# A change to a kernel

A Trainium2 kernel in Tile for eight cores. Each change is traced through the code before it is run; then its result is given, and at the end why.

## The inputs

From the reference program:

~~~python
kernel_name = 'mk_xattn_ffn_d1_seqx_r8_7a9b1c'
~~~

The reference program's inputs, by name, type and shape, before any split over the cores:

~~~text
x: bfloat16 [8, 56, 128]
ctx_768: bfloat16 [8, 1500, 96]
L0_xattn_w_q: bfloat16 [128, 1024]
L0_xattn_w_k: bfloat16 [96, 1024]
L0_xattn_w_v: bfloat16 [96, 1024]
L0_xattn_w_out: bfloat16 [1024, 128]
L0_xattn_b_out: bfloat16 [128]
L0_ffn_rhs: bfloat16 [128, 128]
~~~

## The kernel

This version passes the check below.

~~~python
from concourse import mybir
from concourse.bass import MemoryType
from concourse.masks import make_identity
BF = mybir.dt.bfloat16
F32 = mybir.dt.float32
I16 = mybir.dt.int16
AF = mybir.ActivationFunctionType
ALU = mybir.AluOpType
AX = mybir.AxisListType
ET = mybir.EngineType
SQ, D, SKV, DC, NH = 56, 128, 1500, 96, 16
KP, KT = 125, 12
NQ = NH * SQ
LN_EPS = 1e-5
FLOOR = 1e-12
FLOOR_D = FLOOR * LN_EPS ** 0.5
MAGIC = 12582912.0
def input_shard_spec():
    b = ("core_a", "core_b", "hbm")
    return {"x": (b, None, None), "ctx_768": (b, None, None)}
def kernel(tc, ins, outs):
    nc = tc.nc
    out = outs[0]
    V, A, P, T = nc.vector, nc.scalar, nc.gpsimd, nc.tensor
    with (
        tc.tile_pool(name="const", bufs=1) as cp,
        tc.tile_pool(name="work", bufs=2) as wp,
        tc.manual_schedule(engines={ET.PE, ET.Activation, ET.DVE, ET.SP}),
    ):
        def ct(shape, dt, name):
            return cp.tile(shape, dt, name=name)
        x_sb = ct([SQ, D], BF, "x_sb")
        wq = ct([D, 2, 512], BF, "wq")
        wk = ct([DC, 2, 512], BF, "wk")
        wv = ct([DC, 1024], BF, "wv")
        wo = ct([128, 8, D], BF, "wo")
        ctx = ct([KP, KT, DC], BF, "ctx")
        rhs = ct([D, D], BF, "rhs")
        bo = ct([1, D], BF, "bo")
        wk_d = ins["L0_xattn_w_k"][:, :].rearrange("d (a n) -> d a n", a=2)
        wq_d = ins["L0_xattn_w_q"][:, :].rearrange("d (a n) -> d a n", a=2)
        ctx_d = ins["ctx_768"][0, :, :].rearrange("(p t) d -> p t d", p=KP)
        S = nc.sync
        S.dma_start(out=x_sb[:], in_=ins["x"][0, :, :])
        S.dma_start(out=wk[:, 0, :], in_=wk_d[:, 0, :])
        S.dma_start(out=wq[:, 0, :], in_=wq_d[:, 0, :])
        for i in range(3):
            S.dma_start(out=ctx[:, 4 * i:4 * i + 4, :], in_=ctx_d[:, 4 * i:4 * i + 4, :])
        S.dma_start(out=wk[:, 1, :], in_=wk_d[:, 1, :])
        S.dma_start(out=wq[:, 1, :], in_=wq_d[:, 1, :])
        S.dma_start(out=wv[:], in_=ins["L0_xattn_w_v"][:, :])
        S.dma_start(out=wo[:], in_=ins["L0_xattn_w_out"][:, :].rearrange("(c p) n -> p c n", p=128))
        S.dma_start(out=rhs[:], in_=ins["L0_ffn_rhs"][:, :])
        S.dma_start(out=bo[:], in_=ins["L0_xattn_b_out"][None, :])
        A.preload_act_table_set("natural_log_exp_and_others")
        wd = ct([128, 128], BF, "wd")
        V.memset(wd[:], 0.0)
        qbd = ct([128, 8, 2, SQ], BF, "qbd")
        V.memset(qbd[:], 0.0)
        wkT = ct([128, 8, 128], BF, "wkT")
        V.memset(wkT[:, :, DC:], 0.0)
        ident = ct([128, 128], BF, "ident")
        make_identity(nc, ident[:])
        eps = ct([128, 1], F32, "eps")
        P.memset(eps[:], LN_EPS)
        onesf = ct([SQ, 128], F32, "onesf")
        P.memset(onesf[:], 1.0)
        ctxT = ct([DC, KT, 128], BF, "ctxT")
        P.memset(ctxT[:, :, KP:], 0.0)
        ctxa = ct([KP, KT, DC + 1], BF, "ctxa")
        P.memset(ctxa[:, :, DC:], 1.0)
        ones = ct([1, 128], BF, "ones")
        P.memset(ones[:], 1.0)
        yT = ct([128, 8, 128], BF, "yT")
        P.memset(yT[:, :, SQ:], 0.0)
        xb = ct([128, D], F32, "xb")
        P.memset(xb[:], 0.0)
        for i in range(3):
            P.tensor_copy(ctxa[:, 4 * i:4 * i + 4, :DC], ctx[:, 4 * i:4 * i + 4, :])
        R = ct([DC, SQ], F32, "R")
        xcT = ct([128, SQ], BF, "xcT")
        qk = ct([DC, NQ], BF, "qk")
        with tc.tile_pool(name="pp", bufs=1, space=MemoryType.PSUM) as pp:
            warm = pp.tile([128, 512], F32, name="warm")
            def dummy(n, w=128):
                for _ in range(n):
                    T.matmul(warm[:, :w], wd[:], wd[:, :w], start=True, stop=True)
            st = ct([SQ, 6], F32, "st1")
            V.bn_stats(st[:], x_sb[:])
            mv = ct([SQ, 2], F32, "mv1")
            V.bn_aggr(mv[:], st[:])
            lv = ct([SQ, 1], F32, "lv1")
            A.activation(lv[:], mv[:, 1:2], AF.Ln, bias=eps[:SQ, :])
            r1 = ct([SQ, 1], F32, "r1")
            A.activation(r1[:], lv[:], AF.Exp, scale=-0.5)
            xc = ct([SQ, D], BF, "xc")
            V.tensor_scalar(xc[:], x_sb[:], mv[:, 0:1], None, ALU.subtract)
            diag = ct([SQ, SQ], F32, "diag")
            dummy(24)
            ps_wk = pp.tile([128, 4, 128], BF, name="ps_wk")
            for c in range(4):
                T.transpose(ps_wk[:, c, :DC], wk[:, 0, c * 128:(c + 1) * 128], ident[:DC, :DC])
            A.activation(wkT[:, 0:4, :DC], ps_wk[:, :, :DC], AF.Copy)
            ps_x = pp.tile([128, SQ], BF, name="ps_x")
            T.transpose(ps_x[:], xc[:], ident[:SQ, :SQ])
            V.tensor_copy(xcT[:], ps_x[:])
            V.tensor_scalar(diag[:], ident[:SQ, :SQ], r1[:], None, ALU.mult)
            dummy(2)
            ps_q = pp.tile([128, 4, SQ], F32, name="ps_q")
            for c in range(4):
                T.matmul(ps_q[:, c, :], wq[:, 0, c * 128:(c + 1) * 128], xcT[:], start=True, stop=True)
            V.tensor_copy(qbd[:64, 0:4, 0, :], ps_q[:64, :, :])
            A.activation(qbd[64:, 0:4, 1, :], ps_q[64:, :, :], AF.Copy)
            ps_r = pp.tile([128, SQ], F32, name="ps_r")
            T.matmul(ps_r[:], onesf[:], diag[:], start=True, stop=True)
            A.activation(R[:], ps_r[:DC, :], AF.Copy)
            ps_c = [pp.tile([DC, 4, 128], BF, name=f"ps_c{i}", tag=("ps_c0" if i != 1 else "ps_c1")) for i in range(3)]
            def ctx_t(i):
                for t in range(4):
                    T.transpose(ps_c[i][:, t, :KP], ctx[:, 4 * i + t, :], ident[:KP, :KP])
            def ctx_cp(i):
                A.activation(ctxT[:, 4 * i:4 * i + 4, :KP], ps_c[i][:, :, :KP], AF.Copy)
            ctx_t(0)
            ctx_cp(0)
            ps_k = pp.tile([128, 4, 2, SQ], F32, name="ps_k")
            for c in range(4):
                T.matmul(ps_k[:, c, :, :], wkT[:, c, :], qbd[:, c, :, :], start=True, stop=True)
            V.tensor_tensor(qk[:, 0:448].rearrange("p (h s) -> p h s", s=SQ), ps_k[:DC, :, :, :].rearrange("p c b s -> p (c b) s"),
                            R[:].unsqueeze(1).to_broadcast([DC, 8, SQ]), op=ALU.mult)
            ctx_t(1)
            ctx_cp(1)
            ctx_t(2)
            ctx_cp(2)
        steps = []
        for g in range(3):
            q0 = 384 * g
            if g < 2:
                for i in range(3):
                    steps.append((g, q0, 384, list(range(4 * i, 4 * i + 4))))
            else:
                steps.append((g, q0, 128, list(range(0, 6))))
                steps.append((g, q0, 128, list(range(6, 12))))
        oT = ct([DC, NQ], BF, "oT")
        rl = ct([128, 7], F32, "rl")
        with (
            tc.tile_pool(name="ps", bufs=2, space=MemoryType.PSUM, reuse_waits="tile") as sp,
            tc.tile_pool(name="pa", bufs=1, space=MemoryType.PSUM, reuse_waits="tile") as pa,
            tc.tile_pool(name="pm", bufs=1, space=MemoryType.PSUM, reuse_waits="tile") as pm,
        ):
            sc_t, pt_t = {}, {}
            def qk_step(s):
                g, q0, w, keys = steps[s]
                if g < 2:
                    sc = sp.tile([128, 1536], F32, name="sc", tag="s")
                    for j, k in enumerate(keys):
                        lo, hi = j * 384, (j + 1) * 384
                        cut = (lo // 512 + 1) * 512
                        for a, b in ((lo, min(hi, cut)), (cut, hi)):
                            if a < b:
                                T.matmul(sc[:, a:b], ctxT[:, k, :], qk[:, q0 + a - lo:q0 + b - lo], start=True, stop=True)
                else:
                    if s == 6:
                        sc = sp.tile([128, 1536], F32, name="sc", tag="s")
                    else:
                        sc = sc_t[6]
                    o = 0 if s == 6 else 768
                    for j, k in enumerate(keys):
                        T.matmul(sc[:, o + j * 128:o + (j + 1) * 128], ctxT[:, k, :], qk[:, q0:q0 + 128], start=True, stop=True)
                sc_t[s] = sc
            def exp_step(s):
                g, q0, w, keys = steps[s]
                n = w * len(keys)
                o = 768 if s == 7 else 0
                pt = wp.tile([128, 1536], BF, name="pt", tag=f"pt{g // 2}")
                A.activation(pt[:, :n], sc_t[s][:, o:o + n], AF.Exp, scale=0.125)
                pt_t[s] = pt
            acc_t = {}
            def av_step(s):
                g, q0, w, keys = steps[s]
                if g not in acc_t:
                    acc_t[g] = pa.tile([128, 3, DC + 1], F32, name="acc", tag="acc")
                nt = w // 128
                for j, k in enumerate(keys):
                    for a in range(nt):
                        T.matmul(acc_t[g][:, a, :], pt_t[s][:KP, j * w + a * 128:j * w + (a + 1) * 128], ctxa[:, k, :],
                                 start=(k == 0 and a == 0), stop=(k == KT - 1), skip_group_check=True)
            on_t = {}
            def norm_step(g):
                nt = 3 if g < 2 else 1
                acc = acc_t[g]
                r = rl[:, 3 * g:3 * g + nt]
                V.reciprocal(r, acc[:, :nt, DC])
                on = wp.tile([128, 3, DC], BF, name="on", tag="on")
                if nt > 1:
                    V.tensor_tensor(on[:, :nt, :], acc[:, :nt, :DC], r.unsqueeze(2).to_broadcast([128, nt, DC]), op=ALU.mult)
                else:
                    V.tensor_scalar(on[:, 0, :], acc[:, 0, :DC], r, None, ALU.mult)
                on_t[g] = on
            def ot_step(g, ps):
                nt = 3 if g < 2 else 1
                for a in range(nt):
                    T.transpose(ps[:DC, a, :], on_t[g][:, a, :], ident[:])
                V.tensor_copy(oT[:, 384 * g:384 * g + 128 * nt], ps[:DC, :nt, :].rearrange("p a b -> p (a b)"))
            def y_step(c0, c1, ps):
                n = c1 - c0
                for c in range(c0, c1):
                    T.matmul(ps[:, c - c0, :], wv[:, c * 128:(c + 1) * 128], oT[:, c * 112:(c + 1) * 112], start=True, stop=True)
                V.tensor_copy(yT[:64, c0:c1, :SQ], ps[:64, :n, :SQ])
            def y_step2(c0, c1, ps, eng):
                n = c1 - c0
                if eng is A:
                    A.activation(yT[64:, c0:c1, :SQ], ps[64:, :n, SQ:], AF.Copy)
                else:
                    V.tensor_copy(yT[64:, c0:c1, :SQ], ps[64:, :n, SQ:])
            qk_step(0)
            exp_step(0)
            qk_step(1)
            exp_step(1)
            ps_wk2 = pm.tile([128, 4, 128], BF, name="ps_wk2", tag="m")
            for c in range(4):
                T.transpose(ps_wk2[:, c, :DC], wk[:, 1, c * 128:(c + 1) * 128], ident[:DC, :DC])
            V.tensor_copy(wkT[:, 4:8, :DC], ps_wk2[:, :, :DC])
            qk_step(2)
            exp_step(2)
            av_step(0)
            ps_q2 = pm.tile([128, 4, SQ], F32, name="ps_q2", tag="m")
            for c in range(4):
                T.matmul(ps_q2[:, c, :], wq[:, 1, c * 128:(c + 1) * 128], xcT[:], start=True, stop=True)
            V.tensor_copy(qbd[:64, 4:8, 0, :], ps_q2[:64, :, :])
            V.tensor_copy(qbd[64:, 4:8, 1, :], ps_q2[64:, :, :])
            av1 = True
            ps_k2 = pm.tile([128, 4, 2, SQ], F32, name="ps_k2", tag="m")
            for c in range(4):
                T.matmul(ps_k2[:, c, :, :], wkT[:, 4 + c, :], qbd[:, 4 + c, :, :], start=True, stop=True)
            V.tensor_tensor(qk[:, 448:896].rearrange("p (h s) -> p h s", s=SQ), ps_k2[:DC, :, :, :].rearrange("p c b s -> p (c b) s"),
                            R[:].unsqueeze(1).to_broadcast([DC, 8, SQ]), op=ALU.mult)
            qk_step(3)
            exp_step(3)
            av_step(1)
            wom = ct([128, 8], F32, "wom")
            woc = ct([128, 8, 130], BF, "woc")
            P.memset(woc[:, :, D:129], 0.0)
            for i in range(4):
                V.tensor_reduce(wom[:, 2 * i:2 * i + 2], wo[:, 2 * i:2 * i + 2, :], axis=AX.X, op=ALU.add)
            V.tensor_scalar(wom[:], wom[:], 1.0 / D, None, ALU.mult)
            V.tensor_copy(woc[:, :, 129], wom[:])
            for c in range(8):
                V.tensor_scalar(woc[:, c, :D], wo[:, c, :], wom[:, c:c + 1], None, ALU.subtract)
            qk_step(4)
            exp_step(4)
            av_step(2)
            norm_step(0)
            qk_step(5)
            exp_step(5)
            av_step(3)
            ps_oA = pm.tile([128, 3, 128], BF, name="ps_oA", tag="m")
            ot_step(0, ps_oA)
            qk_step(6)
            qk_step(7)
            exp_step(6)
            exp_step(7)
            ps_yA = pm.tile([128, 3, 112], F32, name="ps_yA", tag="m")
            y_step(0, 3, ps_yA)
            y_step2(0, 3, ps_yA, V)
            av_step(4)
            ps_rT = pm.tile([D, D], BF, name="ps_rT", tag="m")
            T.transpose(ps_rT[:], rhs[:], ident[:])
            rT = ct([D, D], F32, "rT")
            V.tensor_copy(rT[:], ps_rT[:])
            ram = ct([D, 1], F32, "ram")
            V.tensor_reduce(ram[:], rT[:], axis=AX.X, op=ALU.max, apply_absolute_value=True)
            rsc = ct([D, 1], F32, "rsc")
            V.tensor_scalar(rsc[:], ram[:], FLOOR, 1.0 / 127.0, ALU.max, ALU.mult)
            rinv = ct([D, 1], F32, "rinv")
            V.reciprocal(rinv[:], rsc[:])
            rq = ct([D, D], F32, "rq")
            V.tensor_scalar(rq[:], rT[:], rinv[:], MAGIC, ALU.mult, ALU.add)
            rq2 = ct([D, D], F32, "rq2")
            V.tensor_scalar(rq2[:], rq[:], MAGIC, 127.0, ALU.subtract, ALU.min)
            rs = ct([D, D], F32, "rs")
            V.tensor_scalar(rs[:], rq2[:], -127.0, rsc[:], ALU.max, ALU.mult)
            rhi = ct([D, D], BF, "rhi")
            V.tensor_copy(rhi[:], rs[:])
            rlo = ct([D, D], BF, "rlo")
            V.tensor_sub(rlo[:], rs[:], rhi[:])
            av_step(5)
            norm_step(1)
            tb = sp.tile([128, 1536], F32, name="tb", tag="s")
            att = tb[:, 0:130]
            fw = ct([D, 2, D], BF, "fw")
            ps_fw = pm.tile([D, 2, D], BF, name="ps_fw", tag="m")
            T.transpose(ps_fw[:, 0, :], rhi[:], ident[:])
            T.transpose(ps_fw[:, 1, :], rlo[:], ident[:])
            V.tensor_copy(fw[:], ps_fw[:])
            ps_b = pm.tile([SQ, D], F32, name="ps_b", tag="m")
            T.matmul(ps_b[:], ones[:, :SQ], bo[:], start=True, stop=True)
            V.tensor_add(xb[:SQ, :], ps_b[:], x_sb[:])
            xm = ct([128, 1], F32, "xm")
            V.tensor_reduce(xm[:], xb[:], axis=AX.X, op=ALU.add)
            xa = ct([128, 130], F32, "xa")
            P.memset(xa[:, D:129], FLOOR_D)
            V.tensor_scalar(xa[:, 129:], xm[:], 1.0 / D, None, ALU.mult)
            V.tensor_scalar(xa[:, :D], xb[:], xa[:, 129:], None, ALU.subtract)
            xhi = ct([128, 130], BF, "xhi")
            V.tensor_copy(xhi[:, :130], xa[:])
            xlo = ct([128, 130], BF, "xlo")
            V.tensor_sub(xlo[:, :130], xa[:], xhi[:, :130])
            ps_oB = pm.tile([128, 3, 128], BF, name="ps_oB", tag="m")
            ot_step(1, ps_oB)
            av_step(6)
            ps_yB = pm.tile([128, 3, 112], F32, name="ps_yB", tag="m")
            y_step(3, 6, ps_yB)
            y_step2(3, 6, ps_yB, V)
            T.matmul(att, ident[:], xhi[:, :130], start=True, stop=False, skip_group_check=True)
            T.matmul(att, ident[:], xlo[:, :130], start=False, stop=False, skip_group_check=True)
            for c in range(3):
                T.matmul(att, yT[:, c, :], woc[:, c, :130], start=False, stop=False, skip_group_check=True)
            av_step(7)
            norm_step(2)
            for c in range(3, 6):
                T.matmul(att, yT[:, c, :], woc[:, c, :130], start=False, stop=False, skip_group_check=True)
            ps_oC = pm.tile([128, 1, 128], BF, name="ps_oC", tag="m")
            ot_step(2, ps_oC)
            ps_yC = pm.tile([128, 2, 112], F32, name="ps_yC", tag="m")
            y_step(6, 8, ps_yC)
            y_step2(6, 8, ps_yC, A)
            for c in range(6, 8):
                T.matmul(att, yT[:, c, :], woc[:, c, :130], start=False, stop=(c == 7), skip_group_check=True)
            am = ct([128, 1], F32, "am")
            V.tensor_reduce(am[:], att[:, :129], axis=AX.X, op=ALU.max, apply_absolute_value=True)
            ri = ct([128, 1], F32, "ri")
            V.reciprocal(ri[:], am[:])
            t1 = ct([128, D], I16, "t1")
            V.tensor_scalar(t1[:], att[:, :D], ri[:], 127.0, ALU.mult, ALU.mult)
            mean = ct([128, 1], F32, "mean")
            A.activation(mean[:], att[:, 129:], AF.Copy)
            sqj = ct([128, D], F32, "sqj")
            ssq = ct([128, 1], F32, "ssq")
            A.activation(sqj[:], att[:, :D], AF.Square, accum_out=ssq[:])
            lv2 = ct([128, 1], F32, "lv2")
            A.activation(lv2[:], ssq[:], AF.Ln, bias=eps[:], scale=1.0 / D)
            r2 = ct([128, 1], F32, "r2")
            A.activation(r2[:], lv2[:], AF.Exp, scale=-0.5)
            x2 = ct([128, D], F32, "x2")
            A.activation(x2[:], att[:, :D], AF.Identity, bias=mean[:])
            ps_t = pm.tile([D, 128], BF, name="ps_t", tag="m")
            T.transpose(ps_t[:], t1[:].bitcast(BF), ident[:])
            ls = ct([128, 1], F32, "ls")
            V.tensor_scalar(ls[:], am[:], r2[:], 1.0 / 127.0, ALU.mult, ALU.mult)
            ql = ct([D, 128], BF, "ql")
            V.tensor_scalar(ql[:], ps_t[:].bitcast(I16), 127.0, -127.0, ALU.min, ALU.max)
            ps_f = pm.tile([128, D], F32, name="ps_f", tag="m")
            T.matmul(ps_f[:], ql[:], fw[:, 0, :], start=True, stop=False)
            T.matmul(ps_f[:], ql[:], fw[:, 1, :], start=False, stop=True)
            mine = ct([SQ, D], BF, "mine")
            V.scalar_tensor_tensor(mine[:], ps_f[:SQ, :], ls[:SQ, :], x2[:SQ, :], op0=ALU.mult, op1=ALU.add)
        every = ct([112, 512], BF, "every")
        with tc.collective(replica_groups=[list(range(8))], shared_outs=[every[:]], sems=1) as cc:
            (recv,) = cc.sems
            cc.remote_dma_broadcast_einops(every[:], mine[:], remote_sem=recv, repeat="R (a b) f -> S (R a) (b f)", sizes={"b": 4})
            cc.wait_inc(recv, 16, acquire=[every[:]])
        nc.sync.dma_start(out=out.rearrange("r (a b) f -> (r a) (b f)", b=4), in_=every[:])
~~~

## The check

Each version is built for the chip and then run in the instruction-level simulator with its race detector on. The run must end, and the outputs must be finite and agree with the reference within bounds. A version can fail by a data race, a semaphore race, a deadlock, NaN or inf, wrong values, a read of memory that it has not written, or a refusal by the build. The simulator fills memory that was never written with NaN and refuses most reads of bytes that still belong to an earlier tile. Tile gives a tile its slot at its first write; tiles of one tag take their slots in the order in which the code first writes them, while other ready work may be reordered; a deadlock over slots is found when the kernel is built.

## Change 1, to the kernel above

~~~diff
--- before.py
+++ after.py
@@ -4,6 +4,7 @@
 BF = mybir.dt.bfloat16
 F32 = mybir.dt.float32
 I16 = mybir.dt.int16
+I32 = mybir.dt.int32
 AF = mybir.ActivationFunctionType
 ALU = mybir.AluOpType
 AX = mybir.AxisListType
@@ -15,6 +16,7 @@
 FLOOR = 1e-12
 FLOOR_D = FLOOR * LN_EPS ** 0.5
 MAGIC = 12582912.0
+SAFE = (8.0 * 64.0) ** 2
 def input_shard_spec():
     b = ("core_a", "core_b", "hbm")
     return {"x": (b, None, None), "ctx_768": (b, None, None)}
@@ -22,6 +24,8 @@
     nc = tc.nc
     out = outs[0]
     V, A, P, T = nc.vector, nc.scalar, nc.gpsimd, nc.tensor
+    def nd(later, earlier):
+        tc.declare_no_dep(later.ins, earlier.ins, reason="both only read the bank")
     with (
         tc.tile_pool(name="const", bufs=1) as cp,
         tc.tile_pool(name="work", bufs=2) as wp,
@@ -48,10 +52,10 @@
             S.dma_start(out=ctx[:, 4 * i:4 * i + 4, :], in_=ctx_d[:, 4 * i:4 * i + 4, :])
         S.dma_start(out=wk[:, 1, :], in_=wk_d[:, 1, :])
         S.dma_start(out=wq[:, 1, :], in_=wq_d[:, 1, :])
+        S.dma_start(out=rhs[:], in_=ins["L0_ffn_rhs"][:, :])
+        S.dma_start(out=bo[:], in_=ins["L0_xattn_b_out"][None, :])
         S.dma_start(out=wv[:], in_=ins["L0_xattn_w_v"][:, :])
         S.dma_start(out=wo[:], in_=ins["L0_xattn_w_out"][:, :].rearrange("(c p) n -> p c n", p=128))
-        S.dma_start(out=rhs[:], in_=ins["L0_ffn_rhs"][:, :])
-        S.dma_start(out=bo[:], in_=ins["L0_xattn_b_out"][None, :])
         A.preload_act_table_set("natural_log_exp_and_others")
         wd = ct([128, 128], BF, "wd")
         V.memset(wd[:], 0.0)
@@ -65,26 +69,40 @@
         P.memset(eps[:], LN_EPS)
         onesf = ct([SQ, 128], F32, "onesf")
         P.memset(onesf[:], 1.0)
-        ctxT = ct([DC, KT, 128], BF, "ctxT")
+        ctxT = ct([DC + 1, KT, 128], BF, "ctxT")
         P.memset(ctxT[:, :, KP:], 0.0)
         ctxa = ct([KP, KT, DC + 1], BF, "ctxa")
         P.memset(ctxa[:, :, DC:], 1.0)
         ones = ct([1, 128], BF, "ones")
         P.memset(ones[:], 1.0)
+        onec = ct([128, 1], BF, "onec")
+        P.memset(onec[:], 1.0)
+        for i in range(3):
+            P.tensor_copy(ctxa[:, 4 * i:4 * i + 4, :DC], ctx[:, 4 * i:4 * i + 4, :])
         yT = ct([128, 8, 128], BF, "yT")
         P.memset(yT[:, :, SQ:], 0.0)
         xb = ct([128, D], F32, "xb")
         P.memset(xb[:], 0.0)
-        for i in range(3):
-            P.tensor_copy(ctxa[:, 4 * i:4 * i + 4, :DC], ctx[:, 4 * i:4 * i + 4, :])
+        nm = ct([128, 2, 128], BF, "nm")
+        P.memset(nm[:], 0.0)
+        woc = ct([128, 8, 130], BF, "woc")
+        P.memset(woc[:, :, D:129], 0.0)
+        xa = ct([128, 130], F32, "xa")
+        P.memset(xa[:, D:129], FLOOR_D)
         R = ct([DC, SQ], F32, "R")
         xcT = ct([128, SQ], BF, "xcT")
-        qk = ct([DC, NQ], BF, "qk")
+        qk = ct([DC + 1, NQ], BF, "qk")
         with tc.tile_pool(name="pp", bufs=1, space=MemoryType.PSUM) as pp:
             warm = pp.tile([128, 512], F32, name="warm")
             def dummy(n, w=128):
                 for _ in range(n):
                     T.matmul(warm[:, :w], wd[:], wd[:, :w], start=True, stop=True)
+            ps_wk = pp.tile([128, 4, 128], BF, name="ps_wk")
+            ps_x = pp.tile([128, SQ], BF, name="ps_x")
+            ps_q = pp.tile([128, 4, SQ], F32, name="ps_q")
+            ps_r = pp.tile([128, SQ], F32, name="ps_r")
+            ps_c = [pp.tile([DC, 4, 128], BF, name=f"ps_c{i}") for i in range(2)]
+            ps_k = pp.tile([128, 4, 2, SQ], F32, name="ps_k")
             st = ct([SQ, 6], F32, "st1")
             V.bn_stats(st[:], x_sb[:])
             mv = ct([SQ, 2], F32, "mv1")
@@ -96,41 +114,43 @@
             xc = ct([SQ, D], BF, "xc")
             V.tensor_scalar(xc[:], x_sb[:], mv[:, 0:1], None, ALU.subtract)
             diag = ct([SQ, SQ], F32, "diag")
-            dummy(24)
-            ps_wk = pp.tile([128, 4, 128], BF, name="ps_wk")
+            dummy(21)
             for c in range(4):
                 T.transpose(ps_wk[:, c, :DC], wk[:, 0, c * 128:(c + 1) * 128], ident[:DC, :DC])
             A.activation(wkT[:, 0:4, :DC], ps_wk[:, :, :DC], AF.Copy)
-            ps_x = pp.tile([128, SQ], BF, name="ps_x")
             T.transpose(ps_x[:], xc[:], ident[:SQ, :SQ])
             V.tensor_copy(xcT[:], ps_x[:])
             V.tensor_scalar(diag[:], ident[:SQ, :SQ], r1[:], None, ALU.mult)
-            dummy(2)
-            ps_q = pp.tile([128, 4, SQ], F32, name="ps_q")
+            dummy(4)
             for c in range(4):
                 T.matmul(ps_q[:, c, :], wq[:, 0, c * 128:(c + 1) * 128], xcT[:], start=True, stop=True)
-            V.tensor_copy(qbd[:64, 0:4, 0, :], ps_q[:64, :, :])
-            A.activation(qbd[64:, 0:4, 1, :], ps_q[64:, :, :], AF.Copy)
-            ps_r = pp.tile([128, SQ], F32, name="ps_r")
+            for h in range(2):
+                a = V.tensor_copy(qbd[:64, 2 * h:2 * h + 2, 0, :], ps_q[:64, 2 * h:2 * h + 2, :])
+                b = A.activation(qbd[64:, 2 * h:2 * h + 2, 1, :], ps_q[64:, 2 * h:2 * h + 2, :], AF.Copy)
+                nd(b, a)
+                if h:
+                    nd(a, b0)
+                    nd(b, a0)
+                a0, b0 = a, b
+            def ctx_t(ps, i, ts):
+                for t in ts:
+                    T.transpose(ps[:, t, :KP], ctx[:, 4 * i + t, :], ident[:KP, :KP])
+            ctx_t(ps_c[0], 0, (0, 1))
             T.matmul(ps_r[:], onesf[:], diag[:], start=True, stop=True)
             A.activation(R[:], ps_r[:DC, :], AF.Copy)
-            ps_c = [pp.tile([DC, 4, 128], BF, name=f"ps_c{i}", tag=("ps_c0" if i != 1 else "ps_c1")) for i in range(3)]
-            def ctx_t(i):
-                for t in range(4):
-                    T.transpose(ps_c[i][:, t, :KP], ctx[:, 4 * i + t, :], ident[:KP, :KP])
-            def ctx_cp(i):
-                A.activation(ctxT[:, 4 * i:4 * i + 4, :KP], ps_c[i][:, :, :KP], AF.Copy)
-            ctx_t(0)
-            ctx_cp(0)
-            ps_k = pp.tile([128, 4, 2, SQ], F32, name="ps_k")
+            ctx_t(ps_c[0], 0, (2, 3))
+            A.activation(ctxT[:DC, 0:4, :KP], ps_c[0][:, :, :KP], AF.Copy)
             for c in range(4):
                 T.matmul(ps_k[:, c, :, :], wkT[:, c, :], qbd[:, c, :, :], start=True, stop=True)
-            V.tensor_tensor(qk[:, 0:448].rearrange("p (h s) -> p h s", s=SQ), ps_k[:DC, :, :, :].rearrange("p c b s -> p (c b) s"),
-                            R[:].unsqueeze(1).to_broadcast([DC, 8, SQ]), op=ALU.mult)
-            ctx_t(1)
-            ctx_cp(1)
-            ctx_t(2)
-            ctx_cp(2)
+            def rmult(ps, c0, c1, q0):
+                n = (c1 - c0) * 2
+                return V.tensor_tensor(qk[:DC, q0:q0 + n * SQ].rearrange("p (h s) -> p h s", s=SQ),
+                                       ps[:DC, c0:c1, :, :].rearrange("p c b s -> p (c b) s"),
+                                       R[:].unsqueeze(1).to_broadcast([DC, n, SQ]), op=ALU.mult)
+            rmult(ps_k, 0, 2, 0)
+            rmult(ps_k, 2, 4, 224)
+            ctx_t(ps_c[1], 1, range(4))
+            A.activation(ctxT[:DC, 4:8, :KP], ps_c[1][:, :, :KP], AF.Copy)
         steps = []
         for g in range(3):
             q0 = 384 * g
@@ -140,220 +160,262 @@
             else:
                 steps.append((g, q0, 128, list(range(0, 6))))
                 steps.append((g, q0, 128, list(range(6, 12))))
-        oT = ct([DC, NQ], BF, "oT")
-        rl = ct([128, 7], F32, "rl")
         with (
             tc.tile_pool(name="ps", bufs=2, space=MemoryType.PSUM, reuse_waits="tile") as sp,
             tc.tile_pool(name="pa", bufs=1, space=MemoryType.PSUM, reuse_waits="tile") as pa,
             tc.tile_pool(name="pm", bufs=1, space=MemoryType.PSUM, reuse_waits="tile") as pm,
         ):
-            sc_t, pt_t = {}, {}
-            def qk_step(s):
-                g, q0, w, keys = steps[s]
-                if g < 2:
-                    sc = sp.tile([128, 1536], F32, name="sc", tag="s")
+            def mt(shape, dt, name):
+                return pm.tile(shape, dt, name=name, tag="m")
+            class Att:
+                def __init__(self, kd, sfx):
+                    self.kd, self.sfx = kd, sfx
+                    self.sc, self.pt, self.acc, self.on = {}, {}, {}, {}
+                    self.oT = ct([DC, NQ], BF, "oT" + sfx)
+                    self.rl = ct([128, 7], F32, "rl" + sfx)
+                def scores(self, s, parts=((0, 384),)):
+                    g, q0, w, keys = steps[s]
+                    kd = self.kd
+                    if s == 7:
+                        self.sc[7] = self.sc[6]
+                    else:
+                        self.sc[s] = sp.tile([128, 1536], F32, name="sc" + self.sfx, tag="s")
+                    sc = self.sc[s]
+                    if g < 2:
+                        for p0, p1 in parts:
+                            for j, k in enumerate(keys):
+                                lo, hi = j * 384 + p0, j * 384 + p1
+                                cut = (lo // 512 + 1) * 512
+                                for a, b in ((lo, min(hi, cut)), (cut, hi)):
+                                    if a < b:
+                                        T.matmul(sc[:, a:b], ctxT[:kd, k, :], qk[:kd, q0 + a - j * 384:q0 + b - j * 384],
+                                                 start=True, stop=True)
+                    else:
+                        o = 0 if s == 6 else 768
+                        for j, k in enumerate(keys):
+                            T.matmul(sc[:, o + j * 128:o + (j + 1) * 128], ctxT[:kd, k, :], qk[:kd, q0:q0 + 128], start=True, stop=True)
+                def exp(self, s):
+                    g, q0, w, keys = steps[s]
+                    n = w * len(keys)
+                    o = 768 if s == 7 else 0
+                    pt = wp.tile([128, 1536 if g < 2 else 768], BF, name="pt" + self.sfx, tag=f"pt{g // 2}")
+                    A.activation(pt[:, :n], self.sc[s][:, o:o + n], AF.Exp, scale=0.125)
+                    self.pt[s] = pt
+                def av(self, s, acc=None):
+                    g, q0, w, keys = steps[s]
+                    if g not in self.acc:
+                        self.acc[g] = acc if acc is not None else pa.tile([128, 3, DC + 1], F32, name="acc" + self.sfx, tag="acc")
+                    ac = self.acc[g]
+                    nt = w // 128
                     for j, k in enumerate(keys):
-                        lo, hi = j * 384, (j + 1) * 384
-                        cut = (lo // 512 + 1) * 512
-                        for a, b in ((lo, min(hi, cut)), (cut, hi)):
-                            if a < b:
-                                T.matmul(sc[:, a:b], ctxT[:, k, :], qk[:, q0 + a - lo:q0 + b - lo], start=True, stop=True)
-                else:
-                    if s == 6:
-                        sc = sp.tile([128, 1536], F32, name="sc", tag="s")
+                        for a in range(nt):
+                            T.matmul(ac[:, a, :], self.pt[s][:KP, j * w + a * 128:j * w + (a + 1) * 128], ctxa[:, k, :],
+                                     start=(k == 0 and a == 0), stop=(k == KT - 1), skip_group_check=True)
+                def norm(self, g):
+                    nt = 3 if g < 2 else 1
+                    acc = self.acc[g]
+                    r = self.rl[:, 3 * g:3 * g + nt]
+                    V.reciprocal(r, acc[:, :nt, DC])
+                    on = wp.tile([128, 3, DC], BF, name="on" + self.sfx, tag="on")
+                    if nt > 1:
+                        V.tensor_tensor(on[:, :nt, :], acc[:, :nt, :DC], r.unsqueeze(2).to_broadcast([128, nt, DC]), op=ALU.mult)
                     else:
-                        sc = sc_t[6]
-                    o = 0 if s == 6 else 768
-                    for j, k in enumerate(keys):
-                        T.matmul(sc[:, o + j * 128:o + (j + 1) * 128], ctxT[:, k, :], qk[:, q0:q0 + 128], start=True, stop=True)
-                sc_t[s] = sc
-            def exp_step(s):
-                g, q0, w, keys = steps[s]
-                n = w * len(keys)
-                o = 768 if s == 7 else 0
-                pt = wp.tile([128, 1536], BF, name="pt", tag=f"pt{g // 2}")
-                A.activation(pt[:, :n], sc_t[s][:, o:o + n], AF.Exp, scale=0.125)
-                pt_t[s] = pt
-            acc_t = {}
-            def av_step(s):
-                g, q0, w, keys = steps[s]
-                if g not in acc_t:
-                    acc_t[g] = pa.tile([128, 3, DC + 1], F32, name="acc", tag="acc")
-                nt = w // 128
-                for j, k in enumerate(keys):
+                        V.tensor_scalar(on[:, 0, :], acc[:, 0, :DC], r, None, ALU.mult)
+                    self.on[g] = on
+                def ot(self, g, ps):
+                    nt = 3 if g < 2 else 1
                     for a in range(nt):
-                        T.matmul(acc_t[g][:, a, :], pt_t[s][:KP, j * w + a * 128:j * w + (a + 1) * 128], ctxa[:, k, :],
-                                 start=(k == 0 and a == 0), stop=(k == KT - 1), skip_group_check=True)
-            on_t = {}
-            def norm_step(g):
-                nt = 3 if g < 2 else 1
-                acc = acc_t[g]
-                r = rl[:, 3 * g:3 * g + nt]
-                V.reciprocal(r, acc[:, :nt, DC])
-                on = wp.tile([128, 3, DC], BF, name="on", tag="on")
-                if nt > 1:
-                    V.tensor_tensor(on[:, :nt, :], acc[:, :nt, :DC], r.unsqueeze(2).to_broadcast([128, nt, DC]), op=ALU.mult)
-                else:
-                    V.tensor_scalar(on[:, 0, :], acc[:, 0, :DC], r, None, ALU.mult)
-                on_t[g] = on
-            def ot_step(g, ps):
-                nt = 3 if g < 2 else 1
-                for a in range(nt):
-                    T.transpose(ps[:DC, a, :], on_t[g][:, a, :], ident[:])
-                V.tensor_copy(oT[:, 384 * g:384 * g + 128 * nt], ps[:DC, :nt, :].rearrange("p a b -> p (a b)"))
-            def y_step(c0, c1, ps):
-                n = c1 - c0
+                        T.transpose(ps[:DC, a, :], self.on[g][:, a, :], ident[:])
+                def ot_cp(self, g, ps, eng):
+                    nt = 3 if g < 2 else 1
+                    o, i = self.oT[:, 384 * g:384 * g + 128 * nt], ps[:DC, :nt, :].rearrange("p a b -> p (a b)")
+                    if eng is A:
+                        A.activation(o, i, AF.Copy)
+                    else:
+                        V.tensor_copy(o, i)
+                def y(self, c0, c1, ps):
+                    for c in range(c0, c1):
+                        T.matmul(ps[:, c - c0, :], wv[:, c * 128:(c + 1) * 128], self.oT[:, c * 112:(c + 1) * 112], start=True, stop=True)
+                def y_cp(self, c0, c1, ps, eng):
+                    n = c1 - c0
+                    a = V.tensor_copy(yT[:64, c0:c1, :SQ], ps[:64, :n, :SQ])
+                    if eng is A:
+                        b = A.activation(yT[64:, c0:c1, :SQ], ps[64:, :n, SQ:], AF.Copy)
+                        nd(b, a)
+                    else:
+                        V.tensor_copy(yT[64:, c0:c1, :SQ], ps[64:, :n, SQ:])
+            def att_init(att):
+                T.matmul(att, ident[:], xhi[:, :130], start=True, stop=False, skip_group_check=True)
+                T.matmul(att, ident[:], xlo[:, :130], start=False, stop=False, skip_group_check=True)
+            def att_mm(att, c0, c1):
                 for c in range(c0, c1):
-                    T.matmul(ps[:, c - c0, :], wv[:, c * 128:(c + 1) * 128], oT[:, c * 112:(c + 1) * 112], start=True, stop=True)
-                V.tensor_copy(yT[:64, c0:c1, :SQ], ps[:64, :n, :SQ])
-            def y_step2(c0, c1, ps, eng):
-                n = c1 - c0
-                if eng is A:
-                    A.activation(yT[64:, c0:c1, :SQ], ps[64:, :n, SQ:], AF.Copy)
-                else:
-                    V.tensor_copy(yT[64:, c0:c1, :SQ], ps[64:, :n, SQ:])
-            qk_step(0)
-            exp_step(0)
-            qk_step(1)
-            exp_step(1)
-            ps_wk2 = pm.tile([128, 4, 128], BF, name="ps_wk2", tag="m")
+                    T.matmul(att, yT[:, c, :], woc[:, c, :130], start=False, stop=(c == 7), skip_group_check=True)
+            def ffn(att, mine, sfx, ps_t, ps_f):
+                am = ct([128, 1], F32, "am" + sfx)
+                i_am = V.tensor_reduce(am[:], att[:, :129], axis=AX.X, op=ALU.max, apply_absolute_value=True)
+                sqj = ct([128, D], F32, "sqj" + sfx)
+                ssq = ct([128, 1], F32, "ssq" + sfx)
+                i_sq = A.activation(sqj[:], att[:, :D], AF.Square, accum_out=ssq[:])
+                mean = ct([128, 1], F32, "mean" + sfx)
+                i_mn = A.activation(mean[:], att[:, 129:130], AF.Copy)
+                lv2 = ct([128, 1], F32, "lv2" + sfx)
+                A.activation(lv2[:], ssq[:], AF.Ln, bias=eps[:], scale=1.0 / D)
+                x2 = ct([128, D], F32, "x2" + sfx)
+                i_x2 = A.activation(x2[:], att[:, :D], AF.Identity, bias=mean[:])
+                r2 = ct([128, 1], F32, "r2" + sfx)
+                A.activation(r2[:], lv2[:], AF.Exp, scale=-0.5)
+                ri = ct([128, 1], F32, "ri" + sfx)
+                V.reciprocal(ri[:], am[:])
+                t1 = ct([128, D], I16, "t1" + sfx)
+                i_t1 = V.tensor_scalar(t1[:], att[:, :D], ri[:], 127.0, ALU.mult, ALU.mult)
+                for i in (i_sq, i_mn, i_x2):
+                    nd(i, i_am)
+                    nd(i_t1, i)
+                T.transpose(ps_t, t1[:].bitcast(BF), ident[:])
+                ql = ct([D, 128], BF, "ql" + sfx)
+                V.tensor_scalar(ql[:], ps_t.bitcast(I16), 127.0, -127.0, ALU.min, ALU.max)
+                ls = ct([128, 1], F32, "ls" + sfx)
+                V.tensor_scalar(ls[:], am[:], r2[:], 1.0 / 127.0, ALU.mult, ALU.mult)
+                T.matmul(ps_f, ql[:], fw[:, 0, :], start=True, stop=False)
+                T.matmul(ps_f, ql[:], fw[:, 1, :], start=False, stop=True)
+                V.scalar_tensor_tensor(mine[:], ps_f[:SQ, :], ls[:SQ, :], x2[:SQ, :], op0=ALU.mult, op1=ALU.add)
+            at = Att(DC, "")
+            at.scores(0, ((0, 224), (224, 384)))
+            at.exp(0)
+            ps_c2 = pa.tile([DC, 4, 128], BF, name="ps_c2", tag="acc")
+            ctx_t(ps_c2, 2, range(4))
+            V.tensor_copy(ctxT[:DC, 8:12, :KP], ps_c2[:, :, :KP])
+            ps_wk2 = mt([128, 4, 128], BF, "ps_wk2")
             for c in range(4):
                 T.transpose(ps_wk2[:, c, :DC], wk[:, 1, c * 128:(c + 1) * 128], ident[:DC, :DC])
             V.tensor_copy(wkT[:, 4:8, :DC], ps_wk2[:, :, :DC])
-            qk_step(2)
-            exp_step(2)
-            av_step(0)
-            ps_q2 = pm.tile([128, 4, SQ], F32, name="ps_q2", tag="m")
+            at.scores(1)
+            at.exp(1)
+            ps_q2 = mt([128, 4, SQ], F32, "ps_q2")
             for c in range(4):
                 T.matmul(ps_q2[:, c, :], wq[:, 1, c * 128:(c + 1) * 128], xcT[:], start=True, stop=True)
             V.tensor_copy(qbd[:64, 4:8, 0, :], ps_q2[:64, :, :])
             V.tensor_copy(qbd[64:, 4:8, 1, :], ps_q2[64:, :, :])
-            av1 = True
-            ps_k2 = pm.tile([128, 4, 2, SQ], F32, name="ps_k2", tag="m")
+            at.scores(2)
+            at.exp(2)
+            ps_k2 = mt([128, 4, 2, SQ], F32, "ps_k2")
             for c in range(4):
                 T.matmul(ps_k2[:, c, :, :], wkT[:, 4 + c, :], qbd[:, 4 + c, :, :], start=True, stop=True)
-            V.tensor_tensor(qk[:, 448:896].rearrange("p (h s) -> p h s", s=SQ), ps_k2[:DC, :, :, :].rearrange("p c b s -> p (c b) s"),
-                            R[:].unsqueeze(1).to_broadcast([DC, 8, SQ]), op=ALU.mult)
-            qk_step(3)
-            exp_step(3)
-            av_step(1)
-            wom = ct([128, 8], F32, "wom")
-            woc = ct([128, 8, 130], BF, "woc")
-            P.memset(woc[:, :, D:129], 0.0)
-            for i in range(4):
-                V.tensor_reduce(wom[:, 2 * i:2 * i + 2], wo[:, 2 * i:2 * i + 2, :], axis=AX.X, op=ALU.add)
-            V.tensor_scalar(wom[:], wom[:], 1.0 / D, None, ALU.mult)
-            V.tensor_copy(woc[:, :, 129], wom[:])
-            for c in range(8):
-                V.tensor_scalar(woc[:, c, :D], wo[:, c, :], wom[:, c:c + 1], None, ALU.subtract)
-            qk_step(4)
-            exp_step(4)
-            av_step(2)
-            norm_step(0)
-            qk_step(5)
-            exp_step(5)
-            av_step(3)
-            ps_oA = pm.tile([128, 3, 128], BF, name="ps_oA", tag="m")
-            ot_step(0, ps_oA)
-            qk_step(6)
-            qk_step(7)
-            exp_step(6)
-            exp_step(7)
-            ps_yA = pm.tile([128, 3, 112], F32, name="ps_yA", tag="m")
-            y_step(0, 3, ps_yA)
-            y_step2(0, 3, ps_yA, V)
-            av_step(4)
-            ps_rT = pm.tile([D, D], BF, name="ps_rT", tag="m")
+            rmult(ps_k2, 0, 4, 448)
+            at.av(0)
+            csq = ct([KP, KT, DC], F32, "csq")
+            P.tensor_tensor(csq[:], ctx[:], ctx[:], op=ALU.mult)
+            qsq = ct([DC, NQ], BF, "qsq")
+            P.tensor_tensor(qsq[:, :448], qk[:DC, :448], qk[:DC, :448], op=ALU.mult)
+            P.tensor_tensor(qsq[:, 448:], qk[:DC, 448:], qk[:DC, 448:], op=ALU.mult)
+            ps_rT = mt([D, D], BF, "ps_rT")
             T.transpose(ps_rT[:], rhs[:], ident[:])
             rT = ct([D, D], F32, "rT")
             V.tensor_copy(rT[:], ps_rT[:])
+            at.scores(3)
+            at.exp(3)
+            ps_b = mt([SQ, D], F32, "ps_b")
+            T.matmul(ps_b[:], ones[:, :SQ], bo[:], start=True, stop=True)
+            at.av(1)
             ram = ct([D, 1], F32, "ram")
             V.tensor_reduce(ram[:], rT[:], axis=AX.X, op=ALU.max, apply_absolute_value=True)
+            V.tensor_add(xb[:SQ, :], ps_b[:], x_sb[:])
             rsc = ct([D, 1], F32, "rsc")
             V.tensor_scalar(rsc[:], ram[:], FLOOR, 1.0 / 127.0, ALU.max, ALU.mult)
+            xm = ct([128, 1], F32, "xm")
+            V.tensor_reduce(xm[:], xb[:], axis=AX.X, op=ALU.add)
             rinv = ct([D, 1], F32, "rinv")
             V.reciprocal(rinv[:], rsc[:])
+            V.tensor_scalar(xa[:, 129:], xm[:], 1.0 / D, None, ALU.mult)
             rq = ct([D, D], F32, "rq")
             V.tensor_scalar(rq[:], rT[:], rinv[:], MAGIC, ALU.mult, ALU.add)
+            V.tensor_scalar(xa[:, :D], xb[:], xa[:, 129:], None, ALU.subtract)
             rq2 = ct([D, D], F32, "rq2")
             V.tensor_scalar(rq2[:], rq[:], MAGIC, 127.0, ALU.subtract, ALU.min)
+            xhi = ct([128, 130], BF, "xhi")
+            V.tensor_copy(xhi[:, :130], xa[:])
             rs = ct([D, D], F32, "rs")
             V.tensor_scalar(rs[:], rq2[:], -127.0, rsc[:], ALU.max, ALU.mult)
+            xlo = ct([128, 130], BF, "xlo")
+            V.tensor_sub(xlo[:, :130], xa[:], xhi[:, :130])
             rhi = ct([D, D], BF, "rhi")
             V.tensor_copy(rhi[:], rs[:])
+            cn = ct([KP, KT], F32, "cn")
+            V.tensor_reduce(cn[:, 0:6], csq[:, 0:6, :], axis=AX.X, op=ALU.add)
             rlo = ct([D, D], BF, "rlo")
             V.tensor_sub(rlo[:], rs[:], rhi[:])
-            av_step(5)
-            norm_step(1)
+            at.scores(4)
+            at.exp(4)
+            at.av(2)
+            at.norm(0)
+            V.tensor_reduce(cn[:, 6:12], csq[:, 6:12, :], axis=AX.X, op=ALU.add)
+            ps_fw = mt([D, 2, D], BF, "ps_fw")
+            T.transpose(ps_fw[:, 0, :], rhi[:], ident[:])
+            T.transpose(ps_fw[:, 1, :], rlo[:], ident[:])
+            fw = ct([D, 2, D], BF, "fw")
+            V.tensor_copy(fw[:], ps_fw[:])
+            at.scores(5)
+            at.exp(5)
+            at.av(3)
+            ps_oA = mt([128, 3, 128], BF, "ps_oA")
+            at.ot(0, ps_oA)
+            at.ot_cp(0, ps_oA, V)
+            wom = ct([128, 8], F32, "wom")
+            for i in range(2):
+                V.tensor_reduce(wom[:, 4 * i:4 * i + 4], wo[:, 4 * i:4 * i + 4, :], axis=AX.X, op=ALU.add)
+            V.tensor_reduce(nm[:KP, 1, 0:1], cn[:], axis=AX.X, op=ALU.max)
+            V.tensor_scalar(wom[:], wom[:], 1.0 / D, None, ALU.mult)
+            ps_n = mt([128, 7], F32, "ps_n")
+            at.scores(6)
+            at.scores(7)
+            at.exp(6)
+            at.exp(7)
+            for t in range(7):
+                T.matmul(ps_n[:, t:t + 1], qsq[:, t * 128:(t + 1) * 128], onec[:DC, :], start=True, stop=True)
+            V.tensor_reduce(nm[:, 0, 0:1], ps_n[:], axis=AX.X, op=ALU.max)
+            at.av(4)
+            for c in range(8):
+                V.tensor_scalar(woc[:, c, :D], wo[:, c, :], wom[:, c:c + 1], None, ALU.subtract)
+            V.tensor_copy(woc[:, :, 129], wom[:])
+            ps_yA = mt([128, 3, 112], F32, "ps_yA")
+            at.y(0, 3, ps_yA)
+            at.y_cp(0, 3, ps_yA, V)
+            at.av(5)
+            at.norm(1)
+            ps_nt = mt([128, 2, 128], BF, "ps_nt")
+            for i in range(2):
+                T.transpose(ps_nt[:, i, :], nm[:, i, :], ident[:])
+            bd = ct([1, 2], F32, "bd")
+            V.tensor_reduce(bd[:], ps_nt[0:1, :, :], axis=AX.X, op=ALU.max)
+            flag = ct([1, 1], I32, "flag")
+            V.tensor_scalar(flag[:], bd[:, 0:1], bd[:, 1:2], SAFE, ALU.mult, ALU.is_le)
             tb = sp.tile([128, 1536], F32, name="tb", tag="s")
             att = tb[:, 0:130]
-            fw = ct([D, 2, D], BF, "fw")
-            ps_fw = pm.tile([D, 2, D], BF, name="ps_fw", tag="m")
-            T.transpose(ps_fw[:, 0, :], rhi[:], ident[:])
-            T.transpose(ps_fw[:, 1, :], rlo[:], ident[:])
-            V.tensor_copy(fw[:], ps_fw[:])
-            ps_b = pm.tile([SQ, D], F32, name="ps_b", tag="m")
-            T.matmul(ps_b[:], ones[:, :SQ], bo[:], start=True, stop=True)
-            V.tensor_add(xb[:SQ, :], ps_b[:], x_sb[:])
-            xm = ct([128, 1], F32, "xm")
-            V.tensor_reduce(xm[:], xb[:], axis=AX.X, op=ALU.add)
-            xa = ct([128, 130], F32, "xa")
-            P.memset(xa[:, D:129], FLOOR_D)
-            V.tensor_scalar(xa[:, 129:], xm[:], 1.0 / D, None, ALU.mult)
-            V.tensor_scalar(xa[:, :D], xb[:], xa[:, 129:], None, ALU.subtract)
-            xhi = ct([128, 130], BF, "xhi")
-            V.tensor_copy(xhi[:, :130], xa[:])
-            xlo = ct([128, 130], BF, "xlo")
-            V.tensor_sub(xlo[:, :130], xa[:], xhi[:, :130])
-            ps_oB = pm.tile([128, 3, 128], BF, name="ps_oB", tag="m")
-            ot_step(1, ps_oB)
-            av_step(6)
-            ps_yB = pm.tile([128, 3, 112], F32, name="ps_yB", tag="m")
-            y_step(3, 6, ps_yB)
-            y_step2(3, 6, ps_yB, V)
-            T.matmul(att, ident[:], xhi[:, :130], start=True, stop=False, skip_group_check=True)
-            T.matmul(att, ident[:], xlo[:, :130], start=False, stop=False, skip_group_check=True)
-            for c in range(3):
-                T.matmul(att, yT[:, c, :], woc[:, c, :130], start=False, stop=False, skip_group_check=True)
-            av_step(7)
-            norm_step(2)
-            for c in range(3, 6):
-                T.matmul(att, yT[:, c, :], woc[:, c, :130], start=False, stop=False, skip_group_check=True)
-            ps_oC = pm.tile([128, 1, 128], BF, name="ps_oC", tag="m")
-            ot_step(2, ps_oC)
-            ps_yC = pm.tile([128, 2, 112], F32, name="ps_yC", tag="m")
-            y_step(6, 8, ps_yC)
-            y_step2(6, 8, ps_yC, A)
-            for c in range(6, 8):
-                T.matmul(att, yT[:, c, :], woc[:, c, :130], start=False, stop=(c == 7), skip_group_check=True)
-            am = ct([128, 1], F32, "am")
-            V.tensor_reduce(am[:], att[:, :129], axis=AX.X, op=ALU.max, apply_absolute_value=True)
-            ri = ct([128, 1], F32, "ri")
-            V.reciprocal(ri[:], am[:])
-            t1 = ct([128, D], I16, "t1")
-            V.tensor_scalar(t1[:], att[:, :D], ri[:], 127.0, ALU.mult, ALU.mult)
-            mean = ct([128, 1], F32, "mean")
-            A.activation(mean[:], att[:, 129:], AF.Copy)
-            sqj = ct([128, D], F32, "sqj")
-            ssq = ct([128, 1], F32, "ssq")
-            A.activation(sqj[:], att[:, :D], AF.Square, accum_out=ssq[:])
-            lv2 = ct([128, 1], F32, "lv2")
-            A.activation(lv2[:], ssq[:], AF.Ln, bias=eps[:], scale=1.0 / D)
-            r2 = ct([128, 1], F32, "r2")
-            A.activation(r2[:], lv2[:], AF.Exp, scale=-0.5)
-            x2 = ct([128, D], F32, "x2")
-            A.activation(x2[:], att[:, :D], AF.Identity, bias=mean[:])
-            ps_t = pm.tile([D, 128], BF, name="ps_t", tag="m")
-            T.transpose(ps_t[:], t1[:].bitcast(BF), ident[:])
-            ls = ct([128, 1], F32, "ls")
-            V.tensor_scalar(ls[:], am[:], r2[:], 1.0 / 127.0, ALU.mult, ALU.mult)
-            ql = ct([D, 128], BF, "ql")
-            V.tensor_scalar(ql[:], ps_t[:].bitcast(I16), 127.0, -127.0, ALU.min, ALU.max)
-            ps_f = pm.tile([128, D], F32, name="ps_f", tag="m")
-            T.matmul(ps_f[:], ql[:], fw[:, 0, :], start=True, stop=False)
-            T.matmul(ps_f[:], ql[:], fw[:, 1, :], start=False, stop=True)
+            accC = tb[:, 512:1024].rearrange("p (a b) -> p a b", b=128)[:, :, :DC + 1]
+            tl = tb[:, 1024:1536]
+            att_init(att)
+            att_mm(att, 0, 3)
+            at.av(6, acc=accC)
+            ps_oB = mt([128, 3, 128], BF, "ps_oB")
+            at.ot(1, ps_oB)
+            at.ot_cp(1, ps_oB, A)
+            at.av(7)
+            ps_yB = mt([128, 3, 112], F32, "ps_yB")
+            at.y(3, 6, ps_yB)
+            at.y_cp(3, 6, ps_yB, A)
+            at.norm(2)
+            ps_oC = pa.tile([128, 1, 128], BF, name="ps_oC", tag="acc")
+            at.ot(2, ps_oC)
+            at.ot_cp(2, ps_oC, V)
+            att_mm(att, 3, 6)
+            ps_yC = mt([128, 2, 112], F32, "ps_yC")
+            at.y(6, 8, ps_yC)
             mine = ct([SQ, D], BF, "mine")
-            V.scalar_tensor_tensor(mine[:], ps_f[:SQ, :], ls[:SQ, :], x2[:SQ, :], op0=ALU.mult, op1=ALU.add)
+            at.y_cp(6, 8, ps_yC, A)
+            att_mm(att, 6, 8)
+            ps_t = pa.tile([D, 128], BF, name="ps_t", tag="acc")
+            ps_f = mt([128, D], F32, "ps_f")
+            ffn(att, mine, "", ps_t[:], ps_f[:])
         every = ct([112, 512], BF, "every")
         with tc.collective(replica_groups=[list(range(8))], shared_outs=[every[:]], sems=1) as cc:
             (recv,) = cc.sems
~~~

### Trace

1. Diff in order.
 - I32, SAFE and `nd` added: `nd` calls `declare_no_dep` for two instructions.
 - DMA order: rhs and bo now precede wv and wo.
 - ctxT and qk grow to 97 rows. onec, nm, woc and xa are created early, with Pool memsets.
 - The pp tiles are created up front, and ps_c becomes two tiles. Dummies go 24→21 and 2→4. The qbd copies are halved over V and A with `nd`. ctx transposes are split, and rmult halves are added.
 - ps_c2 moves to pa, tag "acc". Steps become class Att, and scores(0) is split at 224.
 - New: csq, qsq, cn, ps_n, ps_nt, bd, flag.
 - tb is cut into att (0:130), accC (512:1024) and an unused tl.
 - ot_cp(1) and the y_cp upper halves go to A. ps_oC and ps_t use tag "acc".
 - ffn puts `nd` on att's readers.

2. PSUM space. pp holds warm, ps_wk, ps_x, ps_q, ps_r, two ps_c and ps_k: eight banks, the largest being 512*4 = 2048 B. Later, ps takes 2 x 3 banks, pa 1 and pm 1: eight again. ps_k is 448*4 = 1792 B, and ps_c2 is 4*128*2 = 1024 B. Everything fits.

3. Are the new rows 96 of ctxT and qk read unwritten? ctxT row 96 is written only at columns 125:128, and qk row 96 never. Every matmul takes `ctxT[:kd, k, :]` and `qk[:kd, ...]` with kd = DC = 96. qsq reads `qk[:DC, ...]`. Row 96 has no reader.

4. Split of scores(0). Part (0,224): j=0 gives 0:224. j=1 gives lo 384, hi 608, cut 512, so 384:512 from qk 0:128 and 512:608 from qk 128:224. j=3 gives 1152:1376. Part (224,384): j=0 gives 224:384. j=2 gives 992:1024 and 1024:1152, from qk 224:256 and 256:384. j=3 gives 1376:1536 with cut 1536. All 1536 columns are written once and no piece crosses a bank. Each piece is a complete product, so a later `start=True` clearing the bank's bits loses nothing.

5. Keys 8 to 11 are now copied by V from ps_c2 before scores(2), their first reader. ctxT columns 125:128 come from the Pool memset. Group 1 starts at column 384 and reaches 767, so it needs ps_k2's product at 448:896; `rmult(ps_k2, 0, 4, 448)` stands before scores(3).

6. Slots of tag pt0, bufs=2: s0, s1, then s2 reuses s0's. exp(2) is written before av(0), s0's last reader. Does that close a cycle? A waits for av(0). PE runs scores(2), the ps_k2 matmuls, then av(0). The ps_k2 matmuls need V's qbd copies and ps_q2's release, both V work not waiting for exp(2). av(0) needs exp(0), ctxa, and ps_c2 read by V. Middle trip: exp(4) waits for av(2). PE does scores(4) (slot of sc2, freed by exp(2)), then av(2). Last: exp(5) waits for av(3), which needs exp(3) and norm(0). exp(3) waits for av(1), placed after ps_b, whose slot needs only V's copy of ps_rT. No cycle.

7. Tag "acc": ps_c2, acc0, acc1, ps_oC, ps_t. Last readers are V's copy, norm(0), norm(1) and ot_cp(2), each written before the next first write. Tag "m": wk2, q2, k2, rT, b, fw, oA, n, yA, nt, oB, yB, yC, f; each reader precedes the next tile. ps_n, for example, is read by the reduce into nm[:, 0] before y(0, 3) writes ps_yA. Tag "s": tb is the eighth tile and takes sc5's slot after exp(5).

8. accC is `[:, :, :DC + 1]` of a 4 x 128 view of tb's second bank; av(6) and av(7) use a = 0 only, with start at k == 0. att lies in the first bank, so the start bits of one group do not clear the other's. norm(2) reads `acc[:, :1, DC]` and `acc[:, 0, :DC]`, all written.

9. Norm chain. nm is zeroed whole, then column 0 is written: rows 0:125 for i = 1, all 128 for i = 0. ps_n's seven columns come from qsq 0:896 and onec[:96], both bf16. ps_nt is fully written before `ps_nt[0:1, :, :]` reduces to [1, 2]. The flag is computed and never read. The reductions into bf16 are maxima, with no low-precision sum. csq and qsq run on Pool with SBUF operands only. Additions are about 4.6 KiB for csq and 1.8 KiB for qsq, small here.

10. The `nd` pairs on ps_q. `a` reads ps_q[:64] on V and `b` reads ps_q[64:] on A, also crosswise for h = 1. Partitions 0 to 63 and 64 to 127 are different quadrants, and the Trainium skill (PSUM) says accesses of one bank from different quadrants run clean. The qbd writes are disjoint by partition too. y_cp has the same 64 split. If both copies run together, no cell is shared.

11. The `nd` pairs in ffn. V runs `tensor_reduce(am[:], att[:, :129], ...)` and A runs `activation(sqj[:], att[:, :D], AF.Square, ...)`, then reads att[:, 129:130] and att[:, :D]. Both cover all 128 partitions of tb's first bank. Does anything still order them? `nd(i, i_am)` removes each A-after-V edge. A's Square takes inputs only from att, so it waits only for PE's last att matmul (c = 7), as i_am does. Both become ready on the same event, on different queues. Nothing computed by i_am reaches i_sq.

12. The other direction: `nd(i_t1, i)` frees V's `t1` read of att from Square, the mean copy and x2. t1 needs ri, which comes from am on V only. ls, which needs r2 from A, comes later. So t1 is unordered against A's three reads too.

13. Is read against read harmless, as the reason string says? The Trainium skill (PSUM) says any two engines on one bank x quadrant at once raise PSUM_COLLISION, a ScalarE read with a VectorE read included, and that colliding reads mostly return wrong data. Here both read the same columns in all four quadrants. Whether the race detector counts two reads as a bank conflict is not in the printed lines; the check's description does place bank conflicts among races.

14. Remaining places. att[:, :129] includes column 128, written by the xhi/xlo and woc matmuls. ps_t and ps_f are separate tiles and banks. `mine` and the broadcast are unchanged.

15. Weighing. Slots, shapes, bits and coverage close. What stays open is the removed order between V and A on att's bank in ffn, which holds on every schedule since both wait for the same matmul. Forecast: a PSUM bank conflict between the reduce into am and the Square. The main doubt is whether the detector treats two reads as harmless, in which case the version passes.

Verdict before the run: it fails with a data race (chance of passing: 46 in 100).

### Result

The version failed with a data race.

~~~text
concourse.bass_interp.WorkerRaceCondition: Worker process crashed during simulation: 1 (exit code 1), 2 (exit code 1), 3 (exit code 1), 4 (exit code 1), 5 (exit code 1), 6 (exit code 1), 7 (exit code 1), 8 (exit code 1)
Worker 1 raised bass_rust.PsumBankConflict: PSUM bank conflict (core 0): DVE READ(tb_520) and the earlier Activation READ(tb_520) both use PSUM bank 3, partitions 0-31, and nothing orders them: the earlier instruction is Activation instruction #20 and engine DVE is only synchronized with Activation instructions through #19. Two engines may not access one 2048-byte PSUM bank within the same 32-partition quadrant at the same time, reads included and whether or not their bytes overlap (here partitions 0-127 on Activation and 0-127 on DVE): the bank is one single-ported RAM per partition and the h [cut]
Prior Instruction I-572 : ACT Activation wait:S[PE_88]>=237 out=[dt.float32@sqj_570_set:[[128, 128], [1, 128]], dt.float32@ssq_571_set:[[1, 128], [1, 1]]] in=[dt.float32@tb_520_set:[[1536, 128], [1, 128]], 0, 1, 0] func=ActivationFunctionType.Square  update:S[Activation_88]++1 layer=timed_kernel
Current Instruction I-569 : DVE TensorReduce wait:S[PE_88]>=237 out=[dt.float32@am_568_set:[[1, 128], [1, 1]]] in=[dt.float32@tb_520_set:[[1536, 128], [1, 129]]] op=AluOpType.max axis=AxisListType.X apply_absolute_value=True  update:S[DVE_88]++1 layer=timed_kernel
Prior Instruction Traceback:
File "kernel.py", line 418, in kernel
ffn(att, mine, "", ps_t[:], ps_f[:])
File "kernel.py", line 258, in ffn
i_sq = A.activation(sqj[:], att[:, :D], AF.Square, accu
~~~

## Trying a fix

Steps 11 to 13 found it: I-572 is the Square into `sqj`, I-569 the reduce into `am`; both wait only for `S[PE_88]>=237` and read `tb_520`'s bank 3, partitions 0-127. `nd(i, i_am)` removed their order; `nd(i_t1, i)` is the same slip and goes too.

~~~diff
--- before.py
+++ after.py
@@ -269,7 +269,4 @@
                 t1 = ct([128, D], I16, "t1" + sfx)
                 i_t1 = V.tensor_scalar(t1[:], att[:, :D], ri[:], 127.0, ALU.mult, ALU.mult)
-                for i in (i_sq, i_mn, i_x2):
-                    nd(i, i_am)
-                    nd(i_t1, i)
                 T.transpose(ps_t, t1[:].bitcast(BF), ident[:])
                 ql = ct([D, 128], BF, "ql" + sfx)
~~~

Without the loop, the three ScalarE reads wait for `i_am`, and `i_t1` waits for them. None of them needs `t1`, so no cycle closes, and no space is added. The other `nd` pairs stay: they split `ps_q` and the `ps_y` tiles at partition 64, so no quadrant is shared. The main risk is a fault after this point, such as wrong values, which the stop hid; it weighs little. Chance of passing: 91 in 100.

The patched version passed the check.

The run confirms that dropping the loop cures the fault: VectorE's and ScalarE's reads of `att` in `ffn` are ordered again. It did not test the `nd(i, i_am)` and `nd(i_t1, i)` halves one by one, and the patched version was not run on a chip. It gives up the overlap that the loop aimed at, and keeps the `nd` pairs on `ps_q` and in `y_cp`.

## Why change 1 failed

The rule comes from the message and the Trainium skill's PSUM page: no two engines may access one bank within one 32-partition quadrant at once, reads included. The earlier passing kernel makes the same kinds of read on `att` but has no `nd`, so Tile's same-bank edges ordered them.

A chip would be harmed if the reads overlap, and their one shared release makes that likely. The same page measures a ScalarE read against a VectorE read as `PSUM_COLLISION`, status 1004, with mostly wrong data.

The trace in hindsight. The forecast before the run was right, at 46 in 100 for passing. Step 11 decided it by naming the pair and its common release; step 13 supplied the rule.

One number is off. Step 9 says "about 4.6 KiB for csq"; 12 x 96 x 4 is 4608 bytes, 4.5 KiB. Nothing rests on it. Step 1 is too broad on the `y_cp` upper halves: the call with `0, 3` stays on V, and the one with `6, 8` was on A already, so only the call with `3, 6` moved. Step 13 is wrong that the check's description places bank conflicts among races: the printed text lists data races and does not mention bank conflicts.

The doubt in steps 13 and 15, whether the detector counts two reads, is settled: "reads included". Step 12's pairs, `t1` against ScalarE's reads, follow from the code, but the failing run stopped before reporting any; the patched version orders them too. The split at partition 64 in step 10 is untouched by the repair, and the patched version ran clean with it.

To carry over. When a change declares two PSUM accesses on different engines independent, reads included, check the bank and the 32-partition quadrants of both. Accesses in different banks, or in different quadrants of one bank, may go together; in a shared quadrant of one bank they still need an order.
